# A change to a kernel

A Trainium2 kernel in raw Bass. Each change is traced through the code before it is run; then its result is given, and at the end why.

## The inputs

From the reference program:

~~~python
kernel_name = 'mk_macaron_d1_jaxref_r2_2e8390'
~~~

The reference program's inputs, by name, type and shape:

~~~text
L0_attn_x: float32 [8, 2048, 512]
L0_attn_x_proj_w: float32 [96, 512]
L0_attn_x_proj_b: float32 [96]
L0_attn_dt_proj_w: float32 [512, 64]
L0_attn_dt_proj_b: float32 [512]
L0_attn_A_log: float32 [512, 16]
L0_ffn_W_r: float32 [512, 512]
L0_ffn_W_k: float32 [512, 512]
L0_ffn_W_v: float32 [512, 512]
L0_ffn_mu_r: float32 [512]
L0_ffn_mu_k: float32 [512]
~~~

## The kernel

This version passes the check below.

~~~python
from contextlib import ExitStack
import concourse.bass as bass
from concourse import mybir
F32 = mybir.dt.float32
ALU = mybir.AluOpType
ACT = mybir.ActivationFunctionType
P = 128
T = 512
TT = T // P
D = 512
DG = D // P
N = 16
RANK = 64
PROJ = RANK + 2 * N
EPS = 1e-5
RING = 4
BG = 1
H_DEEP = 3
DBX_DEEP = 3
W_DEEP = 2
PER_BATCH = 4
FIRST_LOADED = 16 * 3
WEIGHTS_LOADED = 16 * 6
AHEAD = 1
SUM_LATER = 6
WEIGH_LATER = 6
BEGUN_LATER = 4
STORE_AT = 6
LOAD_AT = 6
LN_LATER = 11
PHASES = 4 * N
def some(piece, lag, *ks):
    return [(piece, k, lag) for k in ks]
ORDER = (some("K1", 0, 0, 1, 2, 3)
         + some("R1", 0, 0, 1, 2)
         + some("V1", 0, 0)
         + some("R1", 0, 3)
         + some("T2", 2, 0, 1, 2)
         + some("V1", 0, 1, 2)
         + some("T2", 2, 3)
         + some("V1", 0, 3)
         + some("K2", 2, 0, 1, 2, 3)
         + some("R2", 2, 0)
         + some("Z", 0, 0, 1, 2, 3)
         + some("R2", 2, 1)
         + some("P", 0, 0)
         + some("R2", 2, 2)
         + some("C", 0, 0)
         + some("D", 0, 0, 1, 2, 3)
         + some("V2", 2, 0)
         + some("R2", 2, 3)
         + some("T1", -1, 0)
         + some("V2", 2, 1)
         + some("T1", -1, 1, 2, 3)
         + some("V2", 2, 2, 3))
PE_COST = {"T": 0.5, "Z": 0.7, "C": 0.3, "V": 0.7, "D": 0.8}
PE_STEPS = {"T": 1, "Z": 1, "K": DG, "R": DG, "V": DG, "P": DG, "C": 1, "D": 1}
ACT_STEPS = {"T": 2, "Z": 1, "K": 2, "R": 1, "V": 0, "P": 2, "C": 1, "D": 1}
LATER = dict(T=0, Z=1, K=1, R=1, V=0, P=1, C=0, D=1, mix=1)
SOFTPLUS_LATER = 1
STATS_SLOT = 10
KIND = {"1": 0, "2": 1, "Z": 2}
LAGS = range(-1, 4)
SPLIT = 16
def tiles_on_vector(m):
    return 2 if m < SPLIT else 1
def tile_of(unit):
    m, q = divmod(unit, TT)
    return (0, 2, 1, 3)[q] if m < SPLIT else q
def on_vector(unit):
    return tile_of(unit) < tiles_on_vector(unit // TT)
SUMS, WEIGHED = (sum(on_vector(u) == own for u in range(4 * N)) for own in (True, False))
def read_of(unit):
    return sum(on_vector(u) == on_vector(unit) for u in range(unit + 1))
def timetable():
    pe, act, dve = ([[] for _ in range(PHASES)] for _ in range(3))
    pool = [[] for _ in range(N)]
    begun_at, filled_at, read_at, normed_at = {}, {}, {}, {}
    steps = [(lag, p, k, s) for p, k, lag in ORDER for s in range(PE_STEPS[p[0]])]
    costs = [PE_COST.get(p[0], 1.0) for _, p, _, _ in steps]
    for r, (lag, p, k, s) in enumerate(steps):
        phase = int(PHASES * sum(costs[:r]) / sum(costs))
        pe[phase].append((lag, p, k, s))
        begun_at.setdefault((p, k), lag * PHASES + phase)
        filled_at[p, k] = lag * PHASES + phase
    in_turn = sorted(filled_at, key=lambda piece: filled_at[piece] % PHASES)
    def place(table, at, *what, most=3):
        while len(table[at % PHASES]) >= most:
            at += 1
        table[at % PHASES].append((at // PHASES,) + what)
        return at
    def give_pool(at, what, k):
        slot = at // 4 + DBX_DEEP - 1
        pool[slot % N].append((slot // N, what, k, 0))
        return 4 * (slot - DBX_DEEP + 2) - 1
    for p, k in in_turn:
        at = filled_at[p, k] + LATER[p[0]]
        for s in range(ACT_STEPS[p[0]]):
            at = place(act, at + (p[0] == "K" and s >= 1), p, k, s)
        read_at[p, k] = at
        if (p, k) == ("D", DG - 1):
            at += SOFTPLUS_LATER
            act[at % PHASES].insert(0, (at // PHASES, "L", 0, 0))
    for p, k in in_turn:
        if p[0] == "T":
            for s in range(2):
                read_at[p, k] = place(dve, read_at[p, k] + LATER["mix"] * (s == 0), p, k, s)
        if p[0] == "V":
            at = place(dve, max(filled_at[p, k], read_at["R" + p[1], k]) + LATER["V"], p, k, 0)
            read_at[p, k] = give_pool(at, "A" + p[1], k)
    for kind, at in (("2", 2 * PHASES + LN_LATER), ("Z", read_at["V1", TT - 1] + 1), ("1", -PHASES + 4 * STATS_SLOT)):
        for s in range(TT + 1):
            if kind == "Z" and s < TT:
                at = read_at["V1", s] + 1
            at = place(dve, at, "S" + kind, 0, s)
        at = give_pool(at, "N" + kind, 0) + 2
        for s in range(TT):
            at = place(act, at, "N" + kind, 0, s, most=2)
        normed_at[kind] = at
    check_order(begun_at, filled_at, read_at, normed_at)
    return pe, act, dve, pool
def check_order(begun_at, filled_at, read_at, normed_at):
    for piece in ("T1", "T2", "Z"):
        kind = piece[-1]
        assert begun_at[piece, 0] > normed_at[kind], (piece, begun_at[piece, 0], normed_at[kind])
    for before, after, wrap in (("T2", "Z", 2), ("Z", "1", 1), ("T1", "2", -2)):
        gap = normed_at[after] - TT - filled_at[before, DG - 1] + wrap * PHASES
        assert gap > 0, (before, after, gap)
    for which in "12":
        assert begun_at["K" + which, 0] > max(read_at["T" + which, g] for g in range(DG)), ("K", which)
        assert begun_at["V" + which, 0] > max(read_at["K" + which, g] for g in range(DG)), ("V", which)
    assert begun_at["P", 0] > max(read_at["Z", g] for g in range(DG))
    assert filled_at["C", 0] > read_at["P", 0]
    flat = [(p, k) for p, k, _ in ORDER]
    for new, old in zip(flat, flat[-RING:] + flat[:-RING]):
        begun = begun_at[new] % PHASES
        read = filled_at[old] % PHASES + read_at[old] - filled_at[old]
        assert begun + PHASES * (filled_at[old] % PHASES > begun) >= read - 1, (new, old)
class Step:
    def __init__(self, i, chunks):
        self.i, self.chunks = i, chunks
    def has(self, lag):
        return 0 <= self.i - lag < self.chunks
    def due(self, entries):
        return [(p, k, s, self.i - lag) for lag, p, k, s in entries if self.has(lag)]
def bank_table(chunks):
    table = {}
    for i in range(-1, chunks + 3):
        for piece, k, lag in ORDER:
            if 0 <= i - lag < chunks:
                table[i - lag, piece, k] = len(table)
    return table
def macaron_kernel(nc, x, ident, wr_t, wk_t, wv_t, mu_r, mu_k, xp_t, xp_b, dt_t, dt_b, a_log, scratch, out):
    chunks = x.shape[0]
    fills = bank_table(chunks)
    pe_share, act_share, dve_share, pool_share = timetable()
    assert chunks % PER_BATCH == 0 and chunks >= 8
    with ExitStack() as ctx:
        def sb(name, shape):
            return ctx.enter_context(nc.sbuf_tensor(name, shape, F32))
        def ps(name, shape):
            return ctx.enter_context(nc.psum_tensor(name, shape, F32))
        def sem(name):
            return ctx.enter_context(nc.semaphore(name))
        eye = sb("eye", [P, P])
        w_r = sb("w_r", [P, DG, D])
        w_k = sb("w_k", [P, DG, D])
        w_v = sb("w_v", [P, DG, D])
        w_x = sb("w_x", [P, DG, PROJ])
        w_dt = sb("w_dt", [RANK + 1, D])
        b_x = sb("b_x", [PROJ, 1])
        mu = sb("mu", [P, 2, DG])
        one_mu = sb("one_mu", [P, 2, DG])
        neg_a = sb("neg_a", [P, DG, N])
        zero = sb("zero", [P, 2, DG])
        eps = sb("eps", [P, TT])
        minus_half = sb("minus_half", [P, TT])
        minus_one = sb("minus_one", [P, TT])
        ones = sb("ones", [P, DG])
        xs = sb("xs", [P, RING, TT, D])
        xn = sb("xn", [P, TT, D])
        mixed = sb("mixed", [P, 2, DG, T + 1])
        carry = sb("carry", [P, 2, 2, DG])
        key = sb("key", [P, DG, T])
        gate = sb("gate", [P, TT, D])
        z_t = sb("z_t", [P, DG, T])
        dt_r = sb("dt_r", [RANK + 1, T])
        bc_t = sb("bc_t", [2 * N, T])
        bc_tok = sb("bc_tok", [P, 2, TT, 2 * N])
        dt = sb("dt", [P, 2, DG, T])
        u = sb("u", [P, DG, T])
        b_all = sb("b_all", [P, 2, BG, T])
        dbx = sb("dbx", [P, DBX_DEEP, DG, T])
        h = sb("h", [P, H_DEEP, DG, T])
        weighed = sb("weighed", [P, W_DEEP, TT - 1, D])
        state = sb("state", [P, N, DG])
        stats = sb("stats", [P, 3, TT, 6])
        mean_var = sb("mean_var", [P, 3, TT, 2])
        rstd = sb("rstd", [P, 3, TT])
        shift = sb("shift", [P, 3, TT])
        spare = sb("spare", [P, 1])
        ring = ps("ring", [P, RING, 512])
        dec = ps("dec", [P, 2, 512])
        h_tok = ps("h_tok", [P, 2, 512])
        first_in = sem("first_in")
        w_k_in = sem("w_k_in")
        w_r_in = sem("w_r_in")
        weights_in = sem("weights_in")
        constants = sem("constants")
        one_mu_ready = sem("one_mu_ready")
        consts = sem("consts")
        a_exp = sem("a_exp")
        x_in = [sem(f"x_in{b}") for b in range(RING)]
        stored = sem("stored")
        scratch_in = sem("scratch_in")
        b_in = [sem(f"b_in{b}") for b in range(2)]
        filled = sem("filled")
        done = [sem(f"done{b}") for b in range(RING)]
        bn_done = [sem(f"bn_done{k}") for k in range(3)]
        stats_ready = [sem(f"stats_ready{k}") for k in range(3)]
        small = [sem(f"small{k}") for k in range(3)]
        normed = [sem(f"normed{k}") for k in range(3)]
        turned = sem("turned")
        carried = sem("carried")
        squared = sem("squared")
        x_added = sem("x_added")
        dt_ready = sem("dt_ready")
        u_ready = sem("u_ready")
        dbx_ready = sem("dbx_ready")
        saved = sem("saved")
        dec_ready = sem("dec_ready")
        scanned = sem("scanned")
        h_turned = sem("h_turned")
        summed = sem("summed")
        weighed_done = sem("weighed_done")
        landed = sem("landed")
        def after(value):
            return value if value > 0 else None
        def ffn_number(kind, j):
            if kind == 0:
                return j if j <= 2 else 2 * j - 2
            return min(2 * j + 3, chunks + j)
        def bank(j, piece, k):
            return fills[j, piece, k] % RING
        def bank_filled(it, j, piece, k):
            return filled, after(fills[j, piece, k] + 1)
        def read_through(it, j, piece, k):
            b = bank(j, piece, k)
            return done[b], after(fills[j, piece, k] // RING + 1)
        def transposed_before(it, phase):
            last = 0
            for i in (it.i - 1, it.i):
                for entries in pe_share[:phase if i == it.i else PHASES]:
                    for lag, piece, k, _ in entries:
                        if piece[0] in "TZ" and (i - lag, piece, k) in fills:
                            last = fills[i - lag, piece, k] + 1
            return last
        def program(eng, body):
            for i in range(-1, chunks + 3):
                body(Step(i, chunks))
        block = ctx.enter_context(nc.Block())
        @block.sync
        def _(sp):
            def dram_chunk(tensor, j):
                return tensor[j].rearrange("(t p) d -> p t d", p=P)
            def load_x(j):
                sp.dma_start(xs[:, j % RING], dram_chunk(x, j)).then_inc(x_in[j % RING], 16)
            load_x(0)
            for dst, src in ((eye[:], ident), (mu[:, 0], mu_r), (mu[:, 1], mu_k)):
                sp.dma_start(dst, src).then_inc(first_in, 16)
            sp.dma_start(w_k[:], wk_t).then_inc(w_k_in, 16)
            sp.dma_start(w_r[:], wr_t).then_inc(w_r_in, 16)
            for dst, src in ((w_v[:], wv_t), (b_x[:], xp_b), (neg_a[:], a_log), (w_x[:], xp_t),
                             (w_dt[0:RANK, :], dt_t), (w_dt[RANK:RANK + 1, :], dt_b)):
                sp.dma_start(dst, src).then_inc(weights_in, 16)
            def load_b(j, group):
                half = group % 2
                rows = scratch[j % 2, BG * group:BG * (group + 1), :].unsqueeze(0).broadcast_to([P, BG, T])
                sp.dma_start(b_all[:, half], rows).then_inc(b_in[half], 16)
            def body(it):
                for group in range(2, N // BG):
                    if group == STORE_AT and it.has(3):
                        j = it.i - 3
                        sp.wait_ge(x_added, TT * (ffn_number(1, j) + 1))
                        sp.dma_start(dram_chunk(out, j), xs[:, j % RING]).then_inc(stored, 16)
                    if group == LOAD_AT and it.has(-1) and it.i >= 0:
                        j = it.i + 1
                        if it.has(3):
                            sp.wait_ge(stored, 16 * (it.i - 2))
                        load_x(j)
                    if it.has(1):
                        sp.wait_ge(dbx_ready, after(N * (it.i - 1) + BG * (group - 1)))
                        load_b(it.i - 1, group)
                if it.has(0):
                    j = it.i
                    sp.wait_ge(*read_through(it, j, "P", 0))
                    sp.dma_start(scratch[j % 2, 0:N // 2], bc_t[0:N // 2, :]).then_inc(scratch_in, 16)
                    if (at := after(N * j - BG)) is not None:
                        sp.wait_ge(dbx_ready, at)
                    sp.dma_start(scratch[j % 2, N // 2:N], bc_t[N // 2:N, :]).then_inc(scratch_in, 16)
                    sp.wait_ge(scratch_in, after(32 * (j + 1)))
                    load_b(j, 0)
                    if (at := after(N * j)) is not None:
                        sp.wait_ge(dbx_ready, at)
                    load_b(j, 1)
            program(sp, body)
            sp.wait_ge(stored, 16 * chunks)
        @block.gpsimd
        def _(pool):
            pool.memset(zero[:], 0.0).then_inc(constants, 1)
            pool.memset(eps[:], EPS).then_inc(constants, 1)
            pool.memset(minus_half[:], -0.5).then_inc(constants, 1)
            pool.memset(minus_one[:], -1.0).then_inc(constants, 1)
            pool.memset(ones[:], 1.0).then_inc(constants, 1)
            pool.memset(mixed[:, :, :, T:T + 1], 0.0).then_inc(constants, 1)
            pool.wait_ge(constants, 6)
            pool.wait_ge(first_in, FIRST_LOADED)
            pool.tensor_scalar(one_mu[:], mu[:], -1.0, 1.0, ALU.mult, ALU.add).then_inc(one_mu_ready, 1)
            def prepare_weights():
                pool.wait_ge(weights_in, WEIGHTS_LOADED)
                pool.tensor_scalar(w_v[:], w_v[:], 0.25, None, ALU.mult).then_inc(consts, 1)
                pool.wait_ge(a_exp, 1)
                pool.tensor_scalar(neg_a[:], neg_a[:], -1.0, None, ALU.mult).then_inc(consts, 1)
            def scale_and_shift(it, j, kind):
                pool.wait_ge(stats_ready[kind], after(TT * (j + 1)))
                if (at := after(TT * j)) is not None:
                    pool.wait_ge(normed[kind], at)
                pool.tensor_tensor(rstd[:, kind], mean_var[:, kind, :, 1], eps[:], ALU.add).then_inc(
                    small[kind], 1)
                pool.tensor_tensor(shift[:, kind], mean_var[:, kind, :, 0], minus_one[:], ALU.mult).then_inc(
                    small[kind], 1)
                pool.wait_ge(small[kind], after(4 * j + 2))
                pool.tensor_tensor(rstd[:, kind], rstd[:, kind], minus_half[:], ALU.pow).then_inc(small[kind], 1)
                pool.wait_ge(small[kind], after(4 * j + 3))
                pool.tensor_tensor(shift[:, kind], shift[:, kind], rstd[:, kind], ALU.mult).then_inc(
                    small[kind], 1)
            def add(it, j, which, t):
                pool.wait_ge(*read_through(it, j, "V" + which, t))
                pool.tensor_tensor(xs[:, j % RING, t], xs[:, j % RING, t], gate[:, t], ALU.add).then_inc(
                    x_added, 1)
            def driving_terms(it, j):
                if (at := after(N * j)) is not None:
                    pool.wait_ge(dbx_ready, at)
                for g in range(DG):
                    if g == 0:
                        pool.wait_ge(dt_ready, j + 1)
                    pool.tensor_tensor(u[:, g], dt[:, j % 2, g], z_t[:, g], ALU.mult).then_inc(u_ready, 1)
            def save_state(j, n):
                pool.tensor_tensor(state[:, n, :], h[:, (N * j + n) % H_DEEP, :, T - 1], ones[:],
                                   ALU.mult).then_inc(saved, 1)
            def drive(it, j, n):
                if (at := after(DG * (N * j + n - DBX_DEEP + 1))) is not None:
                    pool.wait_ge(scanned, at)
                    save_state(*divmod(N * j + n - DBX_DEEP, N))
                if n == 0:
                    pool.wait_ge(u_ready, after(DG * (j + 1)))
                if n % BG == 0:
                    group = n // BG
                    pool.wait_ge(b_in[group % 2], after(16 * (N // BG // 2 * j + group // 2 + 1)))
                b_n = b_all[:, (n // BG) % 2, n % BG].unsqueeze(1).broadcast_to([P, DG, T])
                pool.tensor_tensor(dbx[:, (N * j + n) % DBX_DEEP], u[:], b_n, ALU.mult).then_inc(dbx_ready, 1)
            def accumulate(j, m):
                k, first = N * j + m, tiles_on_vector(m)
                pool.wait_ge(weighed_done, WEIGHED * j + read_of(TT * m + TT - 1))
                if m == SPLIT and m > 0:
                    pool.wait_ge(summed, SUMS * j + read_of(TT * m - 2))
                if k > 0:
                    pool.wait_ge(landed, 16 * k)
                pool.dma_start(xs[:, j % RING, first:TT], weighed[:, k % W_DEEP, first - 1:TT - 1],
                               accum_op=ALU.add).then_inc(landed, 16)
            def body(it):
                for slot in range(N):
                    if it.has(1):
                        drive(it, it.i - 1, slot)
                    for what, k, _, j in it.due(pool_share[slot]):
                        if what[0] == "A":
                            add(it, j, what[1], k)
                        if what[0] == "N":
                            scale_and_shift(it, j, KIND[what[1]])
                    j, m = divmod(N * (it.i - 1) + slot - BEGUN_LATER, N)
                    if 0 <= j < chunks:
                        accumulate(j, m)
                if it.i == -1:
                    prepare_weights()
                if it.has(0):
                    driving_terms(it, it.i)
            program(pool, body)
        @block.scalar
        def _(act):
            act.wait_ge(one_mu_ready, 1)
            def prepare_decays():
                act.wait_ge(weights_in, WEIGHTS_LOADED)
                act.activation(neg_a[:], neg_a[:], ACT.Exp).then_inc(a_exp, 1)
                act.wait_ge(consts, 3)
            def decay(it, j, unit):
                n, g = unit // DG, unit % DG
                if n == 0:
                    act.wait_ge(dt_ready, j + 1)
                if (at := after(N * DG * j + unit - 1)) is not None:
                    act.wait_ge(scanned, at)
                act.activation(dec[:, unit % 2], dt[:, j % 2, g], ACT.Exp,
                               scale=neg_a[:, g, n:n + 1]).then_inc(dec_ready, 1)
            def first_x_prev(it, j, kind):
                q = ffn_number(kind, j)
                if kind == 0:
                    before = 1 if j > 2 else 0
                else:
                    before = 0 if j + 2 < chunks else 1
                if (at := after(DG * q)) is not None:
                    act.wait_ge(turned, at)
                act.copy(carry[:, before], mixed[:, :, :, T]).then_inc(carried, 1)
                act.wait_ge(carried, after(2 * q + 1))
                act.copy(mixed[:, :, :, 0], zero[:] if j % PER_BATCH == 0 else carry[:, kind]).then_inc(carried, 1)
                act.wait_ge(carried, after(2 * q + 2))
            def read_bank(it, j, piece, k, step):
                b = bank(j, piece, k)
                src, free, what = ring[:, b], done[b], piece[0]
                if step == 0:
                    if what == "Z" and k == 0:
                        if (at := after(DG * j)) is not None:
                            act.wait_ge(u_ready, at)
                    if what == "P":
                        if (at := after(32 * j)) is not None:
                            act.wait_ge(scratch_in, at)
                    if what == "C":
                        if (at := after(SUMS * (j - 1))) is not None:
                            act.wait_ge(summed, at)
                    act.wait_ge(*bank_filled(it, j, piece, k))
                    if what == "T" and k == 0:
                        first_x_prev(it, j, KIND[piece[1]])
                if what == "T":
                    ins = act.activation(mixed[:, step, k, 1:T + 1], src, ACT.Copy,
                                         scale=one_mu[:, step, k:k + 1])
                    if step == 1:
                        ins.then_inc(turned, 1)
                elif what == "K" and step == 0:
                    act.activation(key[:, k], src, ACT.Relu).then_inc(free, 1)
                elif what == "K":
                    act.wait_ge(*read_through(it, j, piece, k))
                    act.activation(key[:, k], key[:, k], ACT.Square).then_inc(squared, 1)
                elif what == "R":
                    if (at := after(TT * (ffn_number(KIND[piece[1]], j) - 1) + k + 1)) is not None:
                        act.wait_ge(x_added, at)
                    act.activation(gate[:, k], src, ACT.Tanh, scale=0.5).then_inc(free, 1)
                elif what == "Z":
                    act.copy(z_t[:, k], src).then_inc(free, 1)
                elif what == "P" and step == 0:
                    act.activation(dt_r[0:RANK, :], src[0:RANK], ACT.Identity, bias=b_x[0:RANK])
                elif what == "P":
                    act.activation(bc_t[:], src[RANK:PROJ], ACT.Identity, bias=b_x[RANK:PROJ]).then_inc(free, 1)
                elif what == "C":
                    act.copy(bc_tok[:, j % 2], src[:, 0:TT * 2 * N].rearrange("p (t c) -> p t c", t=TT)).then_inc(
                        free, 1)
                elif what == "D":
                    act.copy(dt[:, j % 2, k], src).then_inc(free, 1)
            def weigh(it, j, unit):
                m, t = unit // TT, tile_of(unit)
                k = N * j + m
                if read_of(unit) == 1:
                    act.wait_ge(*read_through(it, j, "C", 0))
                act.wait_ge(h_turned, N * TT * j + unit + 1)
                if k >= W_DEEP:
                    act.wait_ge(landed, 16 * (k - W_DEEP + 1))
                act.activation(weighed[:, k % W_DEEP, t - 1], h_tok[:, unit % 2], ACT.Copy,
                               scale=bc_tok[:, j % 2, t, N + m:N + m + 1]).then_inc(weighed_done, 1)
            def step_sizes(it, j):
                for g in range(DG):
                    act.wait_ge(*read_through(it, j, "D", g))
                act.activation(dt[:, j % 2], dt[:, j % 2], ACT.Softplus).then_inc(dt_ready, 1)
            def normalize(it, j, kind, t, phase):
                if t == 0:
                    act.wait_ge(small[kind], after(4 * (j + 1)))
                    if (at := after(transposed_before(it, phase))) is not None:
                        act.wait_ge(filled, at)
                act.activation(xn[:, t], xs[:, j % RING, t], ACT.Identity, scale=rstd[:, kind, t:t + 1],
                               bias=shift[:, kind, t:t + 1]).then_inc(normed[kind], 1)
            def body(it):
                for phase in range(PHASES):
                    if phase + AHEAD < PHASES and it.has(1):
                        decay(it, it.i - 1, phase + AHEAD)
                    if phase + AHEAD >= PHASES and it.has(0):
                        decay(it, it.i, phase + AHEAD - PHASES)
                    if not on_vector((phase - WEIGH_LATER) % PHASES):
                        if phase >= WEIGH_LATER and it.has(1):
                            weigh(it, it.i - 1, phase - WEIGH_LATER)
                        if phase < WEIGH_LATER and it.has(2):
                            weigh(it, it.i - 2, phase - WEIGH_LATER + PHASES)
                    for piece, k, step, j in it.due(act_share[phase]):
                        if piece == "L":
                            step_sizes(it, j)
                        elif piece[0] == "N":
                            normalize(it, j, KIND[piece[1]], step, phase)
                        else:
                            read_bank(it, j, piece, k, step)
                if it.i == -1:
                    prepare_decays()
            program(act, body)
        @block.vector
        def _(dve):
            dve.memset(dt_r[RANK:RANK + 1, :], 1.0).then_inc(consts, 1)
            dve.wait_ge(first_in, FIRST_LOADED)
            def scan(it, j, n, g):
                unit = n * DG + g
                if g == 0:
                    dve.wait_ge(dbx_ready, after(N * j + n + 1))
                    if (at := after(TT * (N * j + n - H_DEEP + 1))) is not None:
                        dve.wait_ge(h_turned, at)
                    if (at := after(N * j + n - H_DEEP + 1)) is not None:
                        dve.wait_ge(saved, at)
                dve.wait_ge(dec_ready, after(N * DG * j + unit + 1))
                dve.tensor_tensor_scan(h[:, (N * j + n) % H_DEEP, g], dec[:, unit % 2],
                                       dbx[:, (N * j + n) % DBX_DEEP, g],
                                       0.0 if j % PER_BATCH == 0 else state[:, n, g:g + 1],
                                       ALU.mult, ALU.add).then_inc(scanned, 1)
            def sum_column(it, j, unit):
                m, t = unit // TT, tile_of(unit)
                if unit == 0:
                    dve.wait_ge(*read_through(it, j, "C", 0))
                    dve.wait_ge(normed[2], after(TT * (j + 1)))
                dve.wait_ge(h_turned, N * TT * j + unit + 1)
                if m > 0:
                    dve.wait_ge(summed, SUMS * j + read_of(TT * (m - 1) + 2 * t))
                dve.scalar_tensor_tensor(
                    out=xs[:, j % RING, t], in0=h_tok[:, unit % 2], scalar=bc_tok[:, j % 2, t, N + m:N + m + 1],
                    in1=xs[:, j % RING, t], op0=ALU.mult, op1=ALU.add).then_inc(summed, 1)
            def statistics(it, j, kind, step):
                if step == 0 and kind == 0:
                    dve.wait_ge(x_in[j % RING], after(16 * (j // RING + 1)))
                if step == 0 and kind == 1:
                    dve.wait_ge(summed, SUMS * (j + 1))
                if step == tiles_on_vector(N - 1) and kind == 1:
                    dve.wait_ge(landed, 16 * N * (j + 1))
                if step < TT and kind == 2:
                    dve.wait_ge(x_added, after(TT * ffn_number(0, j) + step + 1))
                if step < TT:
                    if (at := after(TT * j)) is not None:
                        dve.wait_ge(stats_ready[kind], at)
                    dve.bn_stats(stats[:, kind, step], xs[:, j % RING, step]).then_inc(bn_done[kind], 1)
                else:
                    if (at := after(4 * j)) is not None:
                        dve.wait_ge(small[kind], at)
                    dve.wait_ge(bn_done[kind], after(TT * (j + 1)))
                    dve.memset(spare[:], 0.0)
                    for t in range(TT):
                        dve.bn_aggr(mean_var[:, kind, t], stats[:, kind, t]).then_inc(stats_ready[kind], 1)
            def mix(it, j, piece, k, step):
                kind, b = KIND[piece[1]], bank(j, piece, k)
                dve.wait_ge(turned, after(DG * ffn_number(kind, j) + k + 1))
                dst = mixed[:, step, k, 0:T]
                ins = dve.scalar_tensor_tensor(out=dst, in0=ring[:, b], scalar=mu[:, step, k:k + 1], in1=dst,
                                               op0=ALU.mult, op1=ALU.add)
                if step == 1:
                    ins.then_inc(done[b], 1)
            def gate_value(it, j, which, k):
                b = bank(j, "V" + which, k)
                dve.wait_ge(*bank_filled(it, j, "V" + which, k))
                dve.wait_ge(*read_through(it, j, "R" + which, k))
                dve.scalar_tensor_tensor(out=gate[:, k], in0=gate[:, k], scalar=1.0, in1=ring[:, b],
                                         op0=ALU.add, op1=ALU.mult).then_inc(done[b], 1)
            def body(it):
                for phase in range(PHASES):
                    n, unit = phase // 4, phase % 4
                    if it.has(1):
                        scan(it, it.i - 1, n, unit)
                    if on_vector((phase - SUM_LATER) % PHASES):
                        if phase >= SUM_LATER and it.has(1):
                            sum_column(it, it.i - 1, phase - SUM_LATER)
                        if phase < SUM_LATER and it.has(2):
                            sum_column(it, it.i - 2, phase - SUM_LATER + PHASES)
                    for piece, k, step, j in it.due(dve_share[phase]):
                        if piece[0] == "S":
                            statistics(it, j, KIND[piece[1]], step)
                        if piece[0] == "T":
                            mix(it, j, piece, k, step)
                        if piece[0] == "V":
                            gate_value(it, j, piece[1], k)
            program(dve, body)
        @block.tensor
        def _(pe):
            pe.wait_ge(first_in, FIRST_LOADED)
            def turn_h(it, j, unit):
                m, t = unit // TT, tile_of(unit)
                if t == 0:
                    pe.wait_ge(scanned, DG * (N * j + m + 1))
                before, old = (j, unit - 2) if unit >= 2 else (j - 1, unit - 2 + PHASES)
                if before >= 0 and on_vector(old):
                    pe.wait_ge(summed, SUMS * before + read_of(old))
                if before >= 0 and not on_vector(old):
                    pe.wait_ge(weighed_done, WEIGHED * before + read_of(old))
                for g in range(DG):
                    ins = pe.transpose(h_tok[:, unit % 2, g * P:(g + 1) * P],
                                       h[:, (N * j + m) % H_DEEP, g, t * P:(t + 1) * P], eye[:])
                ins.then_inc(h_turned, 1)
            def operands(piece, k, step):
                c = step
                cols = slice(k * P, (k + 1) * P)
                if piece[0] == "K":
                    return w_k[:, c, cols], mixed[:, 1, c, 0:T]
                if piece[0] == "R":
                    return mixed[:, 0, c, cols], w_r[:, c]
                if piece[0] == "V":
                    return key[:, c, cols], w_v[:, c]
                return w_x[:, c], z_t[:, c]
            def fill_bank(it, j, piece, k, step):
                f, b = fills[j, piece, k], bank(j, piece, k)
                what, dst = piece[0], ring[:, bank(j, piece, k)]
                cols = slice(k * P, (k + 1) * P)
                if step == 0:
                    if (j, k) == (0, 0) and what == "K":
                        pe.wait_ge(w_k_in, 16)
                    if (j, k) == (0, 0) and what == "R":
                        pe.wait_ge(w_r_in, 16)
                    if (j, k) == (0, 0) and what == "V":
                        pe.wait_ge(weights_in, WEIGHTS_LOADED)
                        pe.wait_ge(consts, 3)
                    if (at := after(f // RING)) is not None:
                        pe.wait_ge(done[b], at)
                    if what in "TZ":
                        pe.wait_ge(normed[KIND[piece[-1]]], after(TT * (j + 1)))
                    if what == "K" and k == 0:
                        pe.wait_ge(*read_through(it, j, "T" + piece[1], DG - 1))
                    if what == "V" and k == 0:
                        pe.wait_ge(squared, after(DG * (ffn_number(KIND[piece[1]], j) + 1)))
                    if what == "P":
                        pe.wait_ge(*read_through(it, j, "Z", DG - 1))
                    if what == "C":
                        pe.wait_ge(*read_through(it, j, "P", 0))
                if what in "TZ":
                    for t in range(TT):
                        ins = pe.transpose(dst[:, t * P:(t + 1) * P], xn[:, t, cols], eye[:])
                elif what == "C":
                    for t in range(TT):
                        ins = pe.matmul(dst[:, t * 2 * N:(t + 1) * 2 * N], bc_t[:, t * P:(t + 1) * P],
                                        eye[0:2 * N, 0:2 * N], start=True, stop=True)
                elif what == "D":
                    ins = pe.matmul(dst, w_dt[:, cols], dt_r[:], start=True, stop=True)
                else:
                    stationary, moving = operands(piece, k, step)
                    ins = pe.matmul(dst[0:PROJ] if what == "P" else dst, stationary, moving,
                                    start=(step == 0), stop=(step == PE_STEPS[what] - 1))
                if step == PE_STEPS[what] - 1:
                    ins.then_inc(filled, 1)
            def body(it):
                for phase in range(PHASES):
                    if phase >= SUM_LATER and it.has(1):
                        turn_h(it, it.i - 1, phase - SUM_LATER)
                    if phase < SUM_LATER and it.has(2):
                        turn_h(it, it.i - 2, phase - SUM_LATER + PHASES)
                    for piece, k, step, j in it.due(pe_share[phase]):
                        fill_bank(it, j, piece, k, step)
            program(pe, body)
def kernel(L0_attn_x, L0_attn_x_proj_w, L0_attn_x_proj_b, L0_attn_dt_proj_w, L0_attn_dt_proj_b, L0_attn_A_log,
           L0_ffn_W_r, L0_ffn_W_k, L0_ffn_W_v, L0_ffn_mu_r, L0_ffn_mu_k):
    import concourse.bacc as bacc
    import numpy as np
    from concourse.bass_utils import run_bass_kernel_spmd
    def rows(w):
        w = np.asarray(w)
        return np.ascontiguousarray(w.reshape(-1, P, w.shape[1]).transpose(1, 0, 2))
    x = np.asarray(L0_attn_x)
    batch, length, _ = x.shape
    assert length == 4 * T
    arrays = {
        "x": np.ascontiguousarray(x.reshape(batch * length // T, T, D)),
        "ident": np.eye(P, dtype=np.float32),
        "wr_t": rows(np.asarray(L0_ffn_W_r).T),
        "wk_t": rows(np.asarray(L0_ffn_W_k).T),
        "wv_t": rows(np.asarray(L0_ffn_W_v).T),
        "mu_r": np.ascontiguousarray(np.asarray(L0_ffn_mu_r).reshape(DG, P).T),
        "mu_k": np.ascontiguousarray(np.asarray(L0_ffn_mu_k).reshape(DG, P).T),
        "xp_t": rows(np.asarray(L0_attn_x_proj_w).T),
        "xp_b": np.ascontiguousarray(np.asarray(L0_attn_x_proj_b).reshape(PROJ, 1)),
        "dt_t": np.ascontiguousarray(np.asarray(L0_attn_dt_proj_w).T),
        "dt_b": np.ascontiguousarray(np.asarray(L0_attn_dt_proj_b).reshape(1, D)),
        "a_log": rows(np.asarray(L0_attn_A_log)),
    }
    nc = bacc.Bacc("TRN2", target_bir_lowering=False, num_devices=1)
    args = {name: nc.dram_tensor(f"in_{name}", a.shape, mybir.dt.from_np(a.dtype), kind="ExternalInput").ap()
            for name, a in arrays.items()}
    scratch = nc.dram_tensor("scratch_b", (2, N, T), F32, kind="Internal").ap()
    out = nc.dram_tensor("out_y", arrays["x"].shape, F32, kind="ExternalOutput").ap()
    macaron_kernel(nc, **args, scratch=scratch, out=out)
    got = run_bass_kernel_spmd(nc, [{f"in_{name}": a for name, a in arrays.items()}], core_ids=[0])
    return got.results[0]["out_y"].reshape(batch, length, D)
~~~

## The check

Each version is built for the chip and then run in the instruction-level simulator with its race detector on. The run must end, and the outputs must be finite and agree with the reference within bounds. A version can fail by a data race, a semaphore race, a deadlock, NaN or inf, wrong values, a read of memory that it has not written, or a refusal by the build. The simulator fills memory that was never written with NaN and refuses most reads of bytes that still belong to an earlier tile.

## Change 1, to the kernel above

~~~diff
--- before.py
+++ after.py
@@ -2,6 +2,7 @@
 import concourse.bass as bass
 from concourse import mybir
 F32 = mybir.dt.float32
+F32R = mybir.dt.float32r
 ALU = mybir.AluOpType
 ACT = mybir.ActivationFunctionType
 P = 128
@@ -20,7 +21,7 @@
 W_DEEP = 2
 PER_BATCH = 4
 FIRST_LOADED = 16 * 3
-WEIGHTS_LOADED = 16 * 6
+WEIGHTS_LOADED = 16 * 7
 AHEAD = 1
 SUM_LATER = 6
 WEIGH_LATER = 6
@@ -56,7 +57,7 @@
 PE_COST = {"T": 0.5, "Z": 0.7, "C": 0.3, "V": 0.7, "D": 0.8}
 PE_STEPS = {"T": 1, "Z": 1, "K": DG, "R": DG, "V": DG, "P": DG, "C": 1, "D": 1}
 ACT_STEPS = {"T": 2, "Z": 1, "K": 2, "R": 1, "V": 0, "P": 2, "C": 1, "D": 1}
-LATER = dict(T=0, Z=1, K=1, R=1, V=0, P=1, C=0, D=1, mix=1)
+LATER = dict(T=0, Z=1, K=1, R=1, V=0, P=1, C=0, D=1, mix=1, low=0)
 SOFTPLUS_LATER = 1
 STATS_SLOT = 10
 KIND = {"1": 0, "2": 1, "Z": 2}
@@ -105,6 +106,8 @@
         if p[0] == "T":
             for s in range(2):
                 read_at[p, k] = place(dve, read_at[p, k] + LATER["mix"] * (s == 0), p, k, s)
+        if p == "P":
+            read_at[p, k] = place(dve, read_at[p, k] + LATER["low"], p, k, 0)
         if p[0] == "V":
             at = place(dve, max(filled_at[p, k], read_at["R" + p[1], k]) + LATER["V"], p, k, 0)
             read_at[p, k] = give_pool(at, "A" + p[1], k)
@@ -167,7 +170,9 @@
         w_k = sb("w_k", [P, DG, D])
         w_v = sb("w_v", [P, DG, D])
         w_x = sb("w_x", [P, DG, PROJ])
-        w_dt = sb("w_dt", [RANK + 1, D])
+        w_dt_high = sb("w_dt_high", [P, D])
+        w_dt_low = sb("w_dt_low", [P, D])
+        b_dt = sb("b_dt", [P, DG])
         b_x = sb("b_x", [PROJ, 1])
         mu = sb("mu", [P, 2, DG])
         one_mu = sb("one_mu", [P, 2, DG])
@@ -184,11 +189,12 @@
         key = sb("key", [P, DG, T])
         gate = sb("gate", [P, TT, D])
         z_t = sb("z_t", [P, DG, T])
-        dt_r = sb("dt_r", [RANK + 1, T])
+        dt_r = sb("dt_r", [P, T])
         bc_t = sb("bc_t", [2 * N, T])
         bc_tok = sb("bc_tok", [P, 2, TT, 2 * N])
         dt = sb("dt", [P, 2, DG, T])
         u = sb("u", [P, DG, T])
+        w_dt_raw = u[:, 0]
         b_all = sb("b_all", [P, 2, BG, T])
         dbx = sb("dbx", [P, DBX_DEEP, DG, T])
         h = sb("h", [P, H_DEEP, DG, T])
@@ -225,6 +231,8 @@
         squared = sem("squared")
         x_added = sem("x_added")
         dt_ready = sem("dt_ready")
+        w_dt_rounded = sem("w_dt_rounded")
+        projected = sem("projected")
         u_ready = sem("u_ready")
         dbx_ready = sem("dbx_ready")
         saved = sem("saved")
@@ -271,7 +279,8 @@
             sp.dma_start(w_k[:], wk_t).then_inc(w_k_in, 16)
             sp.dma_start(w_r[:], wr_t).then_inc(w_r_in, 16)
             for dst, src in ((w_v[:], wv_t), (b_x[:], xp_b), (neg_a[:], a_log), (w_x[:], xp_t),
-                             (w_dt[0:RANK, :], dt_t), (w_dt[RANK:RANK + 1, :], dt_b)):
+                             (w_dt_raw[0:RANK], dt_t), (w_dt_raw[RANK:P], dt_t),
+                             (b_dt[:], dt_b.rearrange("o (g p) -> p (o g)", p=P))):
                 sp.dma_start(dst, src).then_inc(weights_in, 16)
             def load_b(j, group):
                 half = group % 2
@@ -293,7 +302,7 @@
                         load_b(it.i - 1, group)
                 if it.has(0):
                     j = it.i
-                    sp.wait_ge(*read_through(it, j, "P", 0))
+                    sp.wait_ge(projected, j + 1)
                     sp.dma_start(scratch[j % 2, 0:N // 2], bc_t[0:N // 2, :]).then_inc(scratch_in, 16)
                     if (at := after(N * j - BG)) is not None:
                         sp.wait_ge(dbx_ready, at)
@@ -319,6 +328,8 @@
             def prepare_weights():
                 pool.wait_ge(weights_in, WEIGHTS_LOADED)
                 pool.tensor_scalar(w_v[:], w_v[:], 0.25, None, ALU.mult).then_inc(consts, 1)
+                pool.wait_ge(w_dt_rounded, 1)
+                pool.tensor_tensor(w_dt_low[:].bitcast(F32R), w_dt_raw, w_dt_high[:], ALU.subtract).then_inc(consts, 1)
                 pool.wait_ge(a_exp, 1)
                 pool.tensor_scalar(neg_a[:], neg_a[:], -1.0, None, ALU.mult).then_inc(consts, 1)
             def scale_and_shift(it, j, kind):
@@ -390,6 +401,7 @@
             act.wait_ge(one_mu_ready, 1)
             def prepare_decays():
                 act.wait_ge(weights_in, WEIGHTS_LOADED)
+                act.copy(w_dt_high[:].bitcast(F32R), w_dt_raw).then_inc(w_dt_rounded, 1)
                 act.activation(neg_a[:], neg_a[:], ACT.Exp).then_inc(a_exp, 1)
                 act.wait_ge(consts, 3)
             def decay(it, j, unit):
@@ -445,14 +457,15 @@
                 elif what == "Z":
                     act.copy(z_t[:, k], src).then_inc(free, 1)
                 elif what == "P" and step == 0:
-                    act.activation(dt_r[0:RANK, :], src[0:RANK], ACT.Identity, bias=b_x[0:RANK])
+                    act.activation(dt_r[0:RANK, :].bitcast(F32R), src[0:RANK], ACT.Identity, bias=b_x[0:RANK])
                 elif what == "P":
-                    act.activation(bc_t[:], src[RANK:PROJ], ACT.Identity, bias=b_x[RANK:PROJ]).then_inc(free, 1)
+                    act.activation(bc_t[:], src[RANK:PROJ], ACT.Identity, bias=b_x[RANK:PROJ]).then_inc(
+                        projected, 1)
                 elif what == "C":
                     act.copy(bc_tok[:, j % 2], src[:, 0:TT * 2 * N].rearrange("p (t c) -> p t c", t=TT)).then_inc(
                         free, 1)
                 elif what == "D":
-                    act.copy(dt[:, j % 2, k], src).then_inc(free, 1)
+                    act.activation(dt[:, j % 2, k], src, ACT.Identity, bias=b_dt[:, k:k + 1]).then_inc(free, 1)
             def weigh(it, j, unit):
                 m, t = unit // TT, tile_of(unit)
                 k = N * j + m
@@ -497,7 +510,6 @@
             program(act, body)
         @block.vector
         def _(dve):
-            dve.memset(dt_r[RANK:RANK + 1, :], 1.0).then_inc(consts, 1)
             dve.wait_ge(first_in, FIRST_LOADED)
             def scan(it, j, n, g):
                 unit = n * DG + g
@@ -551,6 +563,11 @@
                                                op0=ALU.mult, op1=ALU.add)
                 if step == 1:
                     ins.then_inc(done[b], 1)
+            def low_half(it, j):
+                b = bank(j, "P", 0)
+                dve.wait_ge(projected, j + 1)
+                dve.scalar_tensor_tensor(out=dt_r[RANK:P, :].bitcast(F32R), in0=ring[0:RANK, b], scalar=b_x[0:RANK],
+                                         in1=dt_r[0:RANK, :], op0=ALU.add, op1=ALU.subtract).then_inc(done[b], 1)
             def gate_value(it, j, which, k):
                 b = bank(j, "V" + which, k)
                 dve.wait_ge(*bank_filled(it, j, "V" + which, k))
@@ -572,6 +589,8 @@
                             statistics(it, j, KIND[piece[1]], step)
                         if piece[0] == "T":
                             mix(it, j, piece, k, step)
+                        if piece == "P":
+                            low_half(it, j)
                         if piece[0] == "V":
                             gate_value(it, j, piece[1], k)
             program(dve, body)
@@ -624,6 +643,8 @@
                     if what == "P":
                         pe.wait_ge(*read_through(it, j, "Z", DG - 1))
                     if what == "C":
+                        pe.wait_ge(projected, j + 1)
+                    if what == "D" and k == 0:
                         pe.wait_ge(*read_through(it, j, "P", 0))
                 if what in "TZ":
                     for t in range(TT):
@@ -633,7 +654,9 @@
                         ins = pe.matmul(dst[:, t * 2 * N:(t + 1) * 2 * N], bc_t[:, t * P:(t + 1) * P],
                                         eye[0:2 * N, 0:2 * N], start=True, stop=True)
                 elif what == "D":
-                    ins = pe.matmul(dst, w_dt[:, cols], dt_r[:], start=True, stop=True)
+                    moving = dt_r[:].bitcast(F32R)
+                    pe.matmul(dst, w_dt_high[:, cols].bitcast(F32R), moving, start=True, stop=False)
+                    ins = pe.matmul(dst, w_dt_low[:, cols].bitcast(F32R), moving, start=False, stop=True)
                 else:
                     stationary, moving = operands(piece, k, step)
                     ins = pe.matmul(dst[0:PROJ] if what == "P" else dst, stationary, moving,
~~~

### Trace

1. Hunks in order.
 - `F32R` is added. `WEIGHTS_LOADED` goes from 96 to 112.
 - `LATER` gains `low=0`. `timetable` places a DVE entry for "P" and moves `read_at["P",0]`.
 - `w_dt` becomes `w_dt_high`, `w_dt_low` and `b_dt`. `dt_r` grows to 128 partitions, and `w_dt_raw = u[:, 0]` aliases `u`.
 - New semaphores are `w_dt_rounded` and `projected`.
 - SP loads `dt_t` twice and `b_dt` once, and waits on `projected` before storing `bc_t`.
 - Pool computes `w_dt_low`. ACT writes `w_dt_high`, writes `dt_r` as F32R, increments `projected` instead of `done[b]`, and adds the bias in "D".
 - DVE loses the memset and gains `low_half`.
 - PE: "C" waits on `projected`, "D" k=0 waits on P's `done`, and "D" becomes two matmuls.

2. Weight count. The tuple holds `w_v`, `b_x`, `neg_a`, `w_x`, raw low half, raw high half and `b_dt`: 7 DMAs, so 7*16 = 112. Each destination is disjoint. `u[:, 0]` is [128, 512], and `dt_t` is [64, 512], loaded into rows 0:64 and 64:128. The count agrees.

3. `b_dt`: `dt_b` is (1, 512), and "o (g p) -> p (o g)" gives [128, 4] with element (p, g) = b[128g+p]. "D" group k writes channels 128k+p on partitions, and the bias is `b_dt[:, k:k+1]`, so the values match. The source's last dimension steps 128 elements. The Trainium skill ("DMA: Bandwidth & Descriptors") says such a DMA lowers to one descriptor per element. That is 512 data descriptors in all, far below its per-engine limit, so this is slow but legal by that page. Whether the builder wants an explicit permission for it is not shown, which leaves a small open risk.

4. `consts`. The DVE memset's increment is gone. Pool now increments after `w_v`, after `w_dt_low` and after `neg_a`, which is 3. The waits stay at 3, in `prepare_decays` and at PE's first V1. Can the startup cycle? ACT waits 112, issues the copy (`w_dt_rounded` = 1) and the Exp (`a_exp` = 1), and only then waits for `consts` 3. Pool waits for 1, subtracts, waits for `a_exp`, and scales. No cycle.

5. Does `u` get overwritten while it still holds raw weights? The first `driving_terms(0)` runs after `pool.wait_ge(dt_ready, 1)`. `dt_ready` comes from ACT in iteration 0, after ACT passed `consts` 3 at the end of iteration -1, and that includes the completed Pool subtraction. ACT's own read finished before `w_dt_rounded`. `act.wait_ge(consts, 3)` together with the `dt_ready` wait closes it.

6. First reads of the new buffers. PE reads `w_dt_high` and `w_dt_low` at D(0), after V1(0) waited for `consts` 3. The high half is covered because Pool waited for `w_dt_rounded`. DVE reads `b_x` with no wait of its own on `weights_in`, but `projected` was raised by ACT after ACT's 112 wait. ACT reads `b_dt` after that same wait.

7. Timetable, since `assert filled_at["C", 0] > read_at["P", 0]` could now fail. Cost before P: K1 16, R1/V1/R1 18.8 (34.8), T2 1.5 (36.3), V1 5.6 (41.9), T2 0.5, V1 2.8 (45.2), K2 16 (61.2), R2 4, Z 2.8 (68), R2 4 (72). P spans 72 to 76, R2 to 80, C to 80.3, D to 83.5. The rest adds 17.2, total 100.7. Phases are int(64*start/100.7). P's last step starts at 75, phase 47. C at 80 is phase 50. D0 and D1 are phase 51, D2 and D3 phase 52.

8. ACT takes P at 47+1 = 48. Nearby entries are R2_1 at 46 and then C at 50, so both P steps fit in 48. The DVE entry starts at 48. Earlier DVE placements are T2 and V1, the latest V1_3 filled at 28, so slot 48 is empty and `read_at` = 48. 50 > 48 holds. The ring rule for P's bank concerns the piece four fills later (R2_2, C, D0, D1): D1 begins at 51, against 48-1. It holds.

9. Does the new entry displace others? The first V2 is filled at phase 54 and T1 at 57. Statistics for kind "1" start at phase -64+40, that is 40, and use 40 and 41. Kind "2" starts at 11. Kind "Z" follows V1, between 20 and 32. None lands on 48, so the other tables stay as they were.

10. Order at phase 48 in a middle iteration. DVE reaches `low_half(j)` after scan unit 48 and whatever sum is due, and waits `projected` >= j+1. ACT at phase 48 first issues `decay` unit 49, needing `scanned` through unit 47, which DVE issued at phase 47. It may weigh unit 42, which needs `h_turned` 43 from PE phase 48. PE there needs `scanned` 44 and the reader of unit 40 (phase 46). P's fill at phase 47 needs the bank of Z1, released by ACT. None needs a DVE item after phase 48. D0 on PE at phase 51 then waits for DVE phase 48. No cycle. At i=0 no scan exists and the chain is shorter; at the last chunk `it.has(0)` governs all engines alike.

11. P's bank. ACT reads 0:64, then 64:96, and the second carries `projected`. The first carries no increment. Is it covered? The skill's PSUM page says the ScalarE queue is strict FIFO, which by itself concerns queue order. DVE reads rows that the first one wrote. ACT streams the two back to back, and the second's completion signal is what the old PE read of `dt_r` also rested on. Completion order for ACT is not spelt out beyond that FIFO statement, so a small residual remains. DVE enters the bank only after `projected`, so ACT and DVE do not meet there. PE refills it only after DVE's `done[b]`.

12. `done[b]` counts: P gave one increment from ACT, now one from DVE. ACT's P step 1 has none. The fill index stays `fills // RING + 1`. Each bank has at most one owner, so no two increments can stand in for each other.

13. Reuse of `dt_r`. ACT writes rows 0:64 of j+1 only after its D(j) reads waited on `filled`, which follows both D matmuls and, through P's `done`, `low_half(j)`. DVE's write of rows 64:128 for j+1 waits on `projected` j+2, behind the same ACT waits. `bc_t`: PE's "C" and SP both wait on `projected` j+1. The overwrite by j+1 is held by `scratch_in` 32*(j+1) and ACT's read of C(j).

14. Operand legality. `low_half`: in0 is PSUM rows 0:64, in1 and scalar are SBUF rows 0:64, and the output is SBUF rows 64:128. It has one PSUM tensor and one SBUF tensor, so the two-SBUF-input quadrant hazard of the VectorE page does not arise. Pool's subtraction touches only SBUF. Both F32R matmul operands are wholly written through F32R views: `w_dt_high` by ACT, `w_dt_low` by Pool, both halves of `dt_r` by ACT and DVE.

15. Arithmetic. Rows 0:64 hold r_high and rows 64:128 hold (psum + b) - r_high. The weights repeat in both halves, so high plus low stationary gives (W_high+W_low)(r_high+r_low). The first matmul has start=True and the second start=False, both on all 128 partitions and 512 columns of one bank, with nothing between.

16. SBUF bytes per partition: eye 512; w_r/w_k/w_v 24576; w_x 1536; high/low/b_dt 4112; small constants 420; xs 32768; xn 8192; mixed 16416; carry 64; key, gate, z_t 24576; dt_r, bc_t 4096; bc_tok 1024; dt 16384; u 8192; b_all 4096; dbx 24576; h 24576; weighed 12288; state 256; statistics group 484. The sum is 209144, against about 208 KiB. About 3,700 bytes remain, which covers small padding.

17. Weighing: no certain fault was met. The riskiest new access is the raw weights staged in `u[:, 0]`, closed by `consts` 3 ahead of `dt_ready`. The asserts hold with P read at 48. The residual doubts are builder acceptance of the strided `b_dt` load and the F32R views. The forecast is a pass.

Verdict before the run: it passes the check (chance of passing: 79 in 100).

### Result

The version was refused by the build.

~~~text
ValueError: Your last dimension for in_dt_b ap.ap=[[1, 128], [128, 4]] isn't contiguous! This results in O(n) DMAs for 1 element each. Fix or silence with `dma_start(..., allow_slow_non_contiguous=True)` or `with nc.allow_non_contiguous_dma(reason=...)`, which add [1, 1] padding
  line 705, in kernel: macaron_kernel(nc, **args, scratch=scratch, out=out)
  line 270, in macaron_kernel: @block.sync
  line 284, in _: sp.dma_start(dst, src).then_inc(weights_in, 16)
~~~

## Trying a fix

The build refuses the load of `b_dt`: the source access pattern of `in_dt_b` is [[1, 128], [128, 4]], so its last dimension takes 4 elements that lie 128 apart. It comes from `dt_b.rearrange("o (g p) -> p (o g)", p=P)`, which change 1 added over the host's (1, 512) row. Step 3 derived this stride, called it legal and left the builder's permission open. A repair can supply element (p, g) = b[128g+p] through contiguous rows of 4. Laying the bias out on the host does so, as `mu_r` and `mu_k` already do; a permission flag would only silence the refusal. The other loads of change 1 read contiguous rows.

~~~diff
--- before.py
+++ after.py
@@ -281,5 +281,5 @@
             for dst, src in ((w_v[:], wv_t), (b_x[:], xp_b), (neg_a[:], a_log), (w_x[:], xp_t),
                              (w_dt_raw[0:RANK], dt_t), (w_dt_raw[RANK:P], dt_t),
-                             (b_dt[:], dt_b.rearrange("o (g p) -> p (o g)", p=P))):
+                             (b_dt[:], dt_b)):
                 sp.dma_start(dst, src).then_inc(weights_in, 16)
             def load_b(j, group):
@@ -695,5 +695,5 @@
         "xp_b": np.ascontiguousarray(np.asarray(L0_attn_x_proj_b).reshape(PROJ, 1)),
         "dt_t": np.ascontiguousarray(np.asarray(L0_attn_dt_proj_w).T),
-        "dt_b": np.ascontiguousarray(np.asarray(L0_attn_dt_proj_b).reshape(1, D)),
+        "dt_b": np.ascontiguousarray(np.asarray(L0_attn_dt_proj_b).reshape(DG, P).T),
         "a_log": rows(np.asarray(L0_attn_A_log)),
     }
~~~

The host array becomes [128, 4] with unit last step, the shape of `b_dt`, and column k still holds the bias of group k. The tuple keeps 7 loads, so `WEIGHTS_LOADED` stays 112, and no buffer grows. The refusal came while SP was being traced, so later engines may still hide a fault: the F32R views, `low_half` across partitions, or a race over `dt_r`. Their waits look closed, so a pass is likelier than not. Chance of passing: 83 in 100.

The patched version passed the check.

The run confirms that the host layout removes the refusal and that the rest of change 1 passes the check; the patched version was not run on a chip. The patch cures the fault for the check: each partition's 4 bias values now lie side by side in the source, where a permission flag would have kept the single-element reads. It gives up no overlap and no part of the change, and adds no wait.

## Why change 1 failed

The rule that decides the case comes from the message: in a raw Bass kernel such as this one, a DMA whose last dimension is strided over several elements is refused unless it is explicitly allowed. Before the change the bias was one row, loaded by `(w_dt[RANK:RANK + 1, :], dt_b)` from an equally contiguous row, so the question did not arise. Moving the bias onto partitions created the transposing read.

On a chip. The build refuses this version, so no program exists and nothing reaches a chip.

The trace in hindsight. Step 3 went wrong in its weighing. It judged the load "slow but legal by that page" and called the builder's permission "a small open risk", over which step 17 forecast a pass. Its argument counted descriptors, and such a count does not show what the builder accepts. The printed code gave a hint: the other parameters with a partition-major layout, such as `"mu_r"` and `"a_log"`, are arranged on the host with `np.ascontiguousarray`, and `load_b` and `dram_chunk` keep step 1 in the last dimension.

Step 11 named its doubt about the completion order of ACT's first P read; the patched version keeps those lines, and the check accepted them. Step 10 stated the phase order without recomputing every wait. It lets ACT weigh unit 42, but `tile_of(42)` is 1 and `tiles_on_vector(10)` is 2, so DVE sums that unit, at phase 48 and ahead of `low_half`. PE's wait for `scanned` 44 belongs to unit 40, where `t == 0`, and not to unit 42. Neither slip changes the finding that there is no cycle, and the patched version keeps this order.

To carry over. When a change adds a DMA through a rearranged DRAM view, write out its step and count pairs: in raw Bass a last dimension with a step above 1 and a count above 1 is refused unless it is explicitly allowed, even for a load of 512 elements.
